# A change to a kernel

A Trainium2 kernel in raw Bass. Each change is traced through the code before it is run; then its result is given, and at the end why.

## The inputs

The reference program's inputs, by name, type and shape:

~~~text
x: float32 [1250, 512]
src: int32 [40000]
dst: int32 [40000]
edge_attr_128: float32 [40000, 128]
edge_weight: float32 [40000]
L0_gnn_wc: float32 [512, 512]
L0_gnn_wn: float32 [512, 512]
L0_gnn_bias: float32 [512]
L1_gnn_Wq: float32 [2, 512, 512]
L1_gnn_bq: float32 [2, 512]
L1_gnn_Wk: float32 [2, 512, 512]
L1_gnn_Wv: float32 [2, 512, 512]
L1_gnn_Wo: float32 [2, 512, 512]
L1_gnn_bo: float32 [2, 512]
L1_gnn_W1: float32 [2, 256, 512]
L1_gnn_b1: float32 [2, 256]
L1_gnn_W2: float32 [2, 512, 256]
L1_gnn_b2: float32 [2, 512]
L1_gnn_g1: float32 [2, 512]
L1_gnn_beta1: float32 [2, 512]
L1_gnn_g2: float32 [2, 512]
L1_gnn_beta2: float32 [2, 512]
L1_gnn_ln_g: float32 [512]
L1_gnn_ln_b: float32 [512]
L2_gnn_W: float32 [512, 512]
L2_gnn_b: float32 [512]
L3_gnn_W_edge: float32 [128, 512]
L3_gnn_b_edge: float32 [512]
L3_gnn_eps: float32 []
L3_gnn_W1: float32 [512, 1024]
L3_gnn_b1: float32 [1024]
L3_gnn_g1: float32 [1024]
L3_gnn_be1: float32 [1024]
L3_gnn_W2: float32 [1024, 512]
L3_gnn_b2: float32 [512]
L3_gnn_g2: float32 [512]
L3_gnn_be2: float32 [512]
L3_gnn_gA: float32 [512]
L3_gnn_bA: float32 [512]
L3_gnn_M1: float32 [512, 1024]
L3_gnn_M2: float32 [1024, 512]
L3_gnn_gB: float32 [512]
L3_gnn_bB: float32 [512]
~~~

## The kernel

This version passes the check below. Parts that the changes do not touch are left out, as marked.

~~~python
import concourse.bass as bass
from concourse import mybir
F32 = mybir.dt.float32
F32R = mybir.dt.float32r
F16 = mybir.dt.float16
BF16 = mybir.dt.bfloat16
I32 = mybir.dt.int32
U32 = mybir.dt.uint32
U16 = mybir.dt.uint16
ALU = mybir.AluOpType
ACT = mybir.ActivationFunctionType
AX = mybir.AxisListType.X
P = 128
N = 1250
D = 512
E = 40000
NB = -(-N // P)
NP = NB * P
# ... lines 19 to 22 left out
GT = 4
GE = GT * P
# ... lines 25 to 29 left out
NG = -(-(E // GE + NB) // 2) * 2
# ... lines 31 to 35 left out
DH = D // H
HP = H // 2
FF = 256
LAYERS = 2
ED = 128
# ... lines 41 to 44 left out
class Steps:
    def __init__(self, nc, eng, sem):
        self.sem, self.eng, self.n = nc.alloc_semaphore(sem) if isinstance(sem, str) else sem, eng, 0
# ... lines 48 to 55 left out
        self.nc, self.at, self.end = nc, start, end
    def take(self, name, shape, dt):
        size = {F32: 4, F32R: 4, I32: 4, U32: 4, F16: 2, BF16: 2, U16: 2}[dt]
        for n in shape[1:]:
            size *= n
        t = self.nc.alloc_sbuf_tensor_at(name, shape, dt, offset=self.at)
        self.at += -(-size // 32) * 32
        assert self.at <= self.end, (name, self.at, self.end)
        return t
# ... lines 65 to 86 left out
def gate(eng, sem, value, passed):
    eng.wait_ge(sem, value)
    eng.sem_inc(passed, 1)
# ... lines 90 to 93 left out
def constants(nc, k):
    made = nc.alloc_semaphore("const_made")
    with nc.Block() as block:
        @block.gpsimd
        def _(pool):
            pool.memset(k.ident[:], 0.0).then_inc(made, 1)
            pool.memset(k.before[:], 1.0).then_inc(made, 1)
            pool.memset(k.ones[:], 1.0).then_inc(made, 1)
            pool.wait_ge(made, 3)
            pool.affine_select(out=k.ident[:], in_=k.ident[:], compare_op=ALU.not_equal, fill=1.0,
                               base=0, pattern=[[-1, P]], channel_multiplier=1).then_inc(made, 1)
            pool.affine_select(out=k.before[:], in_=k.before[:], compare_op=ALU.is_gt, fill=0.0,
                               base=0, pattern=[[1, P]], channel_multiplier=-1).then_inc(made, 1)
            pool.iota(k.node_row[:], pattern=[[1, NP]], base=0, channel_multiplier=0,
                      allow_small_or_imprecise_dtypes=True).then_inc(made, 1)
            pool.iota(k.row128[:], pattern=[[1, P]], base=0, channel_multiplier=0,
                      allow_small_or_imprecise_dtypes=True).then_inc(made, 1)
            pool.iota(k.row128f[:], pattern=[[1, P]], base=0, channel_multiplier=0,
                      allow_small_or_imprecise_dtypes=True).then_inc(made, 1)
            pool.iota(k.groups_row[:], pattern=[[1, NG3]], base=0, channel_multiplier=0,
                      allow_small_or_imprecise_dtypes=True).then_inc(made, 1)
            pool.iota(k.pad_rows[:], pattern=[[0, 1]], base=0, channel_multiplier=1,
                      allow_small_or_imprecise_dtypes=True).then_inc(made, 1)
            pool.memset(k.ones16[:], 1.0).then_inc(made, 1)
            pool.wait_ge(made, 11)
            pool.tensor_copy(k.ident16[:], k.ident[:]).then_inc(made, 1)
            pool.tensor_scalar(k.pad_rows[:], k.pad_rows[:], float(last_rows(NB - 1)), 1.0, ALU.is_ge, ALU.mult).then_inc(made, 1)
            pool.wait_ge(made, 13)
def scatter_edges(pool, S, name, edge_pos, rec, stage, slots_dram, slots, scattered, prefilled):
    st_pos, st_rec = stage
    staged, passed = S(name + "_staged"), S(name + "_passed")
    pool.wait_ge(prefilled, 16)
    with pool.Fori(0, EC // 16) as i:
        for u in range(2):
            pool.tensor_copy(st_pos[:, u, :], edge_pos[:, bass.ds(i * 16 + 8 * u, 8)]).then_inc(staged, 1)
            pool.tensor_copy(st_rec[:, u, :], rec[:].rearrange("p c w -> p (c w)")[:, bass.ds(i * 64 + 32 * u, 32)]).then_inc(staged, 1)
# ... lines 130 to 136 left out
def sort_edges(nc, k, a):
    S = nc.alloc_semaphore
# ... lines 139 to 141 left out
    x_loaded, w_loaded, x_transposed, xt_copied = S("x_loaded"), S("w0_loaded"), S("x_transposed"), S("xt_copied")
# ... lines 143 to 164 left out
    with nc.Block() as block:
        T, OFF, TOT, GRP, GS, M = range(6)
        @block.sync
        def _(sp):
# ... lines 169 to 175 left out
            sp.dma_start(wc[:], a.L0_gnn_wc.rearrange("(c p) n -> p c n", p=P)).then_inc(w_loaded, 16)
            sp.dma_start(wn[:], a.L0_gnn_wn.rearrange("(c p) n -> p c n", p=P)).then_inc(w_loaded, 16)
# ... lines 178 to 189 left out
        def _(pool):
            pool.iota(k.rec[:, :, 3], pattern=[[1, EC]], base=0, channel_multiplier=EC,
                      allow_small_or_imprecise_dtypes=True).then_inc(id_made, 1)
            pool.wait_ge(id_made, 1)
            pool.wait_ge(pos_ready, 1)
            scatter_edges(pool, S, "scatter3", pos3, k.rec, stage, k.slots3_dram, P * NT3, scattered, prefilled)
# ... lines 196 to 284 left out
        def _(pe):
            def offsets(turn, nk):
                pe.wait_ge(totals_ready, turn)
                pe.matmul(ps_off[:, 0:nk], k.before[:], small[:, T, 0:nk], start=True, stop=True).then_inc(offsets_ready, 1)
# ... lines 289 to 297 left out
            pe.wait_ge(w_loaded, 32)
# ... lines 299 to 308 left out
        def _(act):
            for b in range(NB):
                act.wait_ge(x_transposed, b + 1)
                act.copy(xt[:, :, b * P:(b + 1) * P], ps_d[:, b % 4, :].rearrange("p (c n) -> p c n", c=KC)).then_inc(xt_copied, 1)
            for b in range(NB):
                act.wait_ge(dense_done, 2 * b + 2)
                act.copy(k.beta[:, b, :], ps_d[:, (2 * b + 1) % 4, :]).then_inc(dense_copied, 1)
def edge_matrices(nc, k):
    S = nc.alloc_semaphore
    acc_cleared, hots_built, chunk_done, added = S("acc_cleared"), S("hots_built"), S("chunk_done"), S("chunk_added")
    weighted, scattered = S("hots_weighted"), S("scattered1")
    slots_back, passed = S("slots_back"), S("slots_passed")
# ... lines 321 to 326 left out
    with nc.Block() as block:
        @block.gpsimd
        def _(pool):
            pool.memset(acc_a, 0.0).then_inc(acc_cleared, 1)
            scatter_edges(pool, S, "scatter1", k.pos, k.rec, stage, k.slots_dram, P * NT, scattered, k.prefilled1)
        @block.sync
        def _(sp):
            sp.wait_ge(scattered, 16 * EC)
            sp.dma_start(slots[:].rearrange("p t w -> p (t w)"), k.slots_dram.rearrange("(p t) w -> p (t w)", p=P)).then_inc(slots_back, 16)
            sp.wait_ge(slots_back, 16)
        @block.vector
        def _(dve):
            def build(g, u):
                for j in range(GT):
                    t = g * GT + j
                    dve.tensor_scalar(hot_dst[:, u, j, 0, :], k.row128[:], k.slot3_dst[:, bass.ds(t, 1)], None, ALU.is_equal).then_inc(hots_built, 1)
                for j in range(GT):
# ... lines 344 to 346 left out
                    last = dve.tensor_scalar(hot_src[:, u, j, 0:C3], k.node_row[:, 0:C3], k.slot3_src[:, bass.ds(t, 1)], None, ALU.is_equal)
                last.then_inc(hots_built, 1)
            def add(g, u):
                to = dve.value_load(k.place3[0:1, bass.ds(g, 1)], min_val=0, max_val=(NB - 1) * NP + 2 * C3)
                dve.wait_ge(added, g * 2 + 4)
                for c, acc in enumerate((acc_c, acc_a)):
                    dve.wait_ge(chunk_done, g * 2 + c + 5)
                    rows = acc[:, bass.ds(to, C3)]
                    dve.tensor_tensor(rows, k.bank[:, 2 * u + c, 0:C3], rows, ALU.add).then_inc(added, 1)
# ... lines 356 to 370 left out
        def _(act):
            with act.Fori(0, NG3 // 2) as i:
                for u in range(2):
                    g = i * 2 + u
                    act.wait_ge(chunk_done, g * 2 + 2)
                    for j in range(GT):
                        act.wait_ge(hots_built, g * (GT + 1) + j + 1)
                        for q in (1, 2):
                            last = act.activation(hot_dst[:, u, j, 1 + q, :], hot_dst[:, u, j, 0, :], ACT.Copy,
                                                  scale=k.slot_w[:, q, bass.ds(g * GT + j, 1)])
                    last.then_inc(weighted, 1)
        @block.tensor
        def _(pe):
            pe.sem_inc(chunk_done, 4)
# ... lines 385 to 397 left out
def transpose_weights_of_edges(nc, k):
    S = nc.alloc_semaphore
    transposed, copied, stored, summed = S("at_transposed"), S("at_copied"), S("at_stored"), S("deg_summed")
    r = Region(nc, k.acc_end, ARENA_END)
    rows = r.take("at_rows", [P, 2, NP], F32)
    with nc.Block() as block:
        @block.tensor
        def _(pe):
            for s in range(NB):
                if s >= 2:
                    pe.wait_ge(copied, s - 1)
                for b in range(NB):
                    t = pe.transpose(k.bank[:, 4 * (s % 2) + b // 4, b % 4 * P:(b % 4 + 1) * P], k.acc_a[:, b, s * P:(s + 1) * P], k.ident[:])
                t.then_inc(transposed, 1)
        @block.scalar
        def _(act):
            for s in range(NB):
                act.wait_ge(transposed, s + 1)
                if s >= 2:
                    act.wait_ge(stored, 16 * (s - 1))
                act.copy(rows[:, s % 2, 0:2 * 512].rearrange("p (b n) -> p b n", n=512), k.bank[:, 4 * (s % 2):4 * (s % 2) + 2, :])
                act.copy(rows[:, s % 2, 2 * 512:NP], k.bank[:, 4 * (s % 2) + 2, 0:NP - 2 * 512]).then_inc(copied, 1)
        @block.sync
        def _(sp):
            for s in range(NB):
                sp.wait_ge(copied, s + 1)
                sp.dma_start(k.at_dram[s * P:(s + 1) * P, :], rows[:, s % 2, :]).then_inc(stored, 16)
                sp.wait_ge(stored, 16 * (s + 1))
        @block.vector
        def _(dve):
            dve.tensor_reduce(k.deg[:], k.acc_a[:], axis=AX, op=ALU.add).then_inc(summed, 1)
            dve.wait_ge(summed, 1)
def layer0(nc, k):
    S = nc.alloc_semaphore
# ... lines 432 to 438 left out
    with nc.Block() as block:
# ... lines 440 to 462 left out
        def _(act):
            for s in range(NB):
                act.wait_ge(ct_transposed, s + 1)
                act.copy(k.ct[:, s, 0:2 * 512].rearrange("p (b n) -> p b n", n=512), k.bank[:, 3 * (s % 2):3 * (s % 2) + 2, :])
                act.copy(k.ct[:, s, 2 * 512:NP], k.bank[:, 3 * (s % 2) + 2, 0:NP - 2 * 512]).then_inc(ct_copied, 1)
            act.wait_ge(var_ready, 1)
            act.sqrt(norm.dev[:], norm.var[:]).then_inc(dev_ready, 1)
            for b in range(NB):
                act.wait_ge(x1t_done, b + 1)
                act.copy(k.x1t[:, :, b * P:(b + 1) * P], k.bank[:, b % 4, :].rearrange("p (c n) -> p c n", c=KC)).then_inc(x1t_copied, 1)
# ... lines 473 to 495 left out
        def _(sp):
            for b in range(NB):
                sp.wait_ge(x1_ready, b + 1)
                sp.dma_start(k.x1_dram[b * P:(b + 1) * P, :], y[:, b, :]).then_inc(x1_stored, 16)
            sp.wait_ge(x1_stored, 16 * NB)
WIDE = (0, C3, 2 * C3)
# ... lines 502 to 505 left out
def project(nc, k, a, l, at):
    S = at.sem
    w_loaded, w_turned, w_copied = [S(f"wqkv_loaded{j}") for j in range(3)], S("wqkv_turned"), S("wqkv_copied")
# ... lines 509 to 512 left out
    split, saved = S("qk_split"), S("qk_saved")
# ... lines 514 to 516 left out
    whole = r.take("qk_whole", [P, 2, NP], F32)
    high, low = r.take("qk_high", [P, 2, NP], F32R), r.take("qk_low", [P, 2, NP], F32R)
    weights = (a.L1_gnn_Wq, a.L1_gnn_Wk, a.L1_gnn_Wv)
    with nc.Block() as block:
        @block.sync
        def _(sp):
            row = 0
            for v, n in ((a.L1_gnn_bq, KC), (a.L1_gnn_bo, KC), (a.L1_gnn_g1, KC), (a.L1_gnn_beta1, KC), (a.L1_gnn_b1, FF // P),
                         (a.L1_gnn_b2, KC), (a.L1_gnn_g2, KC), (a.L1_gnn_beta2, KC)):
                sp.dma_start(at.vec_rows[row:row + n, :], v[bass.ds(l, 1), :].rearrange("l (c p) -> (l c) p", p=P)).then_inc(v_loaded, 16)
                row += n
            for j in range(3):
                if j >= 2:
                    sp.wait_ge(w_turned, (j - 1) * KC)
                sp.dma_start(w_rows[:, j % 2, :, :], weights[j][bass.ds(l, 1), :, :].rearrange("l (o p) i -> p (l o) i", p=P)).then_inc(w_loaded[j], 16)
            for n in range(2 * HP):
                sp.wait_ge(split, n + 1)
                sp.dma_start(k.qk_dram[2 * (n // HP), n % HP], high[:, n % 2, :].bitcast(F32)).then_inc(saved, 16)
                sp.dma_start(k.qk_dram[2 * (n // HP) + 1, n % HP], low[:, n % 2, :].bitcast(F32)).then_inc(saved, 16)
                sp.wait_ge(saved, 32 * (n + 1))
        @block.tensor
        def _(pe):
            pe.wait_ge(v_loaded, 16 * 8)
            pe.transpose(k.bank[:, 7, 0:at.NV], at.vec_rows[0:at.NV, :], k.ident[0:at.NV, 0:at.NV]).then_inc(v_turned, 1)
            def turn(j):
                pe.wait_ge(w_loaded[j], 16)
# ... lines 543 to 571 left out
        def _(act):
            def copy_weights(j):
                for c in range(KC):
# ... lines 575 to 577 left out
                    act.copy(w_in[:, j % 2, c, :], k.bank[:, (j * KC + c) % 2, :]).then_inc(w_copied, 1)
# ... lines 579 to 581 left out
            for n in range(12):
                act.wait_ge(q_done, n + 1)
                if n % 3 == 0 and n >= 6:
                    act.wait_ge(split, n // 3 - 1)
# ... lines 586 to 588 left out
            for n in range(12):
                act.wait_ge(k_done, n + 1)
                if n % 3 == 0:
                    act.wait_ge(split, n // 3 + 3)
                act.copy(whole[:, n // 3 % 2, WIDE[n % 3]:WIDE[n % 3] + C3], k.bank[:, 2 + n % 4, 0:C3]).then_inc(k_copied, 1)
        @block.vector
        def _(dve):
# ... lines 596 to 602 left out
            for n in range(2 * HP):
                dve.wait_ge(q_copied if n < HP else k_copied, 3 * (n % HP) + 3)
                if n >= 2:
                    dve.wait_ge(saved, 32 * (n - 1))
                me.then(dve.tensor_copy(high[:, n % 2, :], whole[:, n % 2, :]))
                dve.tensor_tensor(low[:, n % 2, :], whole[:, n % 2, :], high[:, n % 2, :].bitcast(F32), ALU.subtract).then_inc(split, 1)
# ... lines 609 to 615 left out
def score_plan():
    plan = [("max", 0, b) for b in range(NB)] + [("turn", 0)]
    for h in range(H):
        b = 0
        for j in range(NB):
            plan.append(("exp", h, j))
            if h + 1 < H and j >= 2:
                for _ in range((2, 2, 2, 2, 1, 1, 0, 0)[j - 2]):
                    plan.append(("max", h + 1, b))
                    b += 1
# ... lines 626 to 632 stand in the diff
    st_done, exp_done, p_ready, pv_done, pv_copied = S("st_done"), S("exp_done"), S("p_ready"), S("pv_done"), S("pv_copied")
    head_done = S("head_done")
    NPT = 3
    r = Region(nc, at.temps, k.tail - 4 * KC * NP)
    keys, queries = r.take("keys", [P, 2, NP], F32R), r.take("queries", [P, 2, NP], F32R)
    q_low = r.take("q_low", [P, NP], F32R)
# ... lines 639 to 641 left out
    parts = r.take("m_parts", [P, NB, 3], BF16)
    mt = r.take("mt", [3, 2, NP], BF16)
    pt = r.take("pt", [P, NPT, NP], F32)
    raw = r.take("raw", [P, W3], F32)
    inv = r.take("inv_s", [P, W3], F32)
    plan = score_plan()
    turns, bank_of = [], {}
    for item in plan:
        for c in range(2 if item[0] == "turn" else 3):
# ... lines 651 to 656 stand in the diff
                u, p = h % 2, h // 2
                own, other, rows = DH * u, DH * (1 - u), slice(DH * u, DH * (u + 1))
                if h >= 2:
                    sp.wait_ge(st_done, 3 * NB * (h - 1))
                for j, (to, kind) in enumerate(((keys[own:own + DH, u, :], 2), (keys[other:other + DH, u, :], 3),
                                                (queries[own:own + DH, u, :], 0), (queries[other:other + DH, u, :], 0),
                                                (q_low[own:own + DH, :], 1))):
                    sp.dma_start(to.bitcast(F32), k.qk_dram[kind, p, rows, :]).then_inc(loaded[u][j], 16)
        @block.tensor
        def _(pe):
# ... lines 667 to 674 left out
            def maximum(h, b):
                u = h % 2
                own = slice(DH * u, DH * (u + 1))
# ... lines 678 to 680 left out
                for at0, wide in CHUNKS:
                    to = k.bank[:, next_bank("max"), 0:wide]
                    pe.matmul(to, queries[:, u, b * P:(b + 1) * P], keys[:, u, at0:at0 + wide], start=True, stop=False)
                    pe.matmul(to, q_low[own, b * P:(b + 1) * P], keys[own, u, at0:at0 + wide], start=False, stop=True).then_inc(scored, 1)
            def turn(h):
                pe.wait_ge(max_ready, h + 1)
                for i in range(2):
                    to = k.bank[0:3, next_bank("turn"), :].bitcast(BF16)
                    for b in range(5):
                        t = pe.transpose(to[:, b * P:(b + 1) * P], parts[:, 5 * i + b, :], k.ident16[:])
                    t.then_inc(max_turned, 1)
            def scores(h, j):
                u = h % 2
                own = slice(DH * u, DH * (u + 1))
                if j == 0:
                    pe.wait_ge(max_copied, 2 * (h + 1))
                for at0, wide in CHUNKS:
                    to = k.bank[:, next_bank("exp"), 0:wide]
                    pe.matmul(to, keys[:, u, j * P:(j + 1) * P], queries[:, u, at0:at0 + wide], start=True, stop=False)
                    pe.matmul(to, keys[own, u, j * P:(j + 1) * P], q_low[own, at0:at0 + wide], start=False, stop=False)
                    pe.matmul(to, k.ones16[:], mt[:, u, at0:at0 + wide], start=False, stop=False)
                    for b in range(wide // P):
                        m = pe.matmul(to[:, b * P:(b + 1) * P], k.mask[:, at0 // P + b, j * P:(j + 1) * P], k.ident16[:],
# ... lines 704 to 727 left out
        def _(act):
            def copy_out(h):
# ... lines 730 to 732 left out
                act.copy(raw[:].rearrange("p (c n) -> p c n", c=3), k.bank[:, RING:RING + 3, 0:C3]).then_inc(pv_copied, 1)
# ... lines 734 to 743 left out
        def _(dve):
# ... lines 745 to 755 left out
            def negate(h):
# ... lines 757 to 759 left out
                for q in range(3):
                    last = dve.tensor_copy(parts[:, :, q], m1[:])
# ... lines 762 to 765 left out
                last.then_inc(max_ready, 1)
# ... lines 767 to 792 left out
def finish_layer(nc, k, a, l, at):
    S = at.sem
    w_loaded, w_turned, w_copied = [S(f"wo12_loaded{j}") for j in range(3)], S("wo12_turned"), S("wo12_copied")
# ... lines 796 to 798 left out
    rows = r.take("wo12_rows", [P, KC, D], F32)
# ... lines 800 to 807 left out
    with nc.Block() as block:
        @block.sync
        def _(sp):
            for j, (w, n, m) in enumerate(((a.L1_gnn_Wo, KC, D), (a.L1_gnn_W1, FP, D), (a.L1_gnn_W2, KC, FF))):
                if j:
                    sp.wait_ge(w_turned, 4 * j)
                sp.dma_start(rows[:, 0:n, 0:m], w[bass.ds(l, 1), :, :].rearrange("l (o p) i -> p (l o) i", p=P)).then_inc(w_loaded[j], 16)
        @block.tensor
        def _(pe):
            for n, (j, c, o, to) in enumerate(turns):
                if c == 0:
                    pe.wait_ge(w_loaded[j], 16)
                if n >= 2:
                    pe.wait_ge(w_copied, n - 1)
                turned(pe, k, n % 2, rows, c, o).then_inc(w_turned, 1)
            pe.wait_ge(w_copied, len(turns))
            n = 0
            def product(w, x, inputs, outputs, done, free):
                nonlocal_n = [0]
                for o in range(outputs):
                    for c in range(3):
# ... lines 829 to 831 left out
                        for i in range(inputs):
                            last = pe.matmul(k.bank[:, 2 + m % 4, 0:C3], w[:, i, o * P:(o + 1) * P], x[:, i, WIDE[c]:WIDE[c] + C3],
                                             start=(i == 0), stop=(i == inputs - 1))
                        last.then_inc(done, 1)
# ... lines 836 to 842 left out
        def _(act):
            for n, (j, c, o, to) in enumerate(turns):
                act.wait_ge(w_turned, n + 1)
                act.copy(to, k.bank[:, n % 2, 0:o * P]).then_inc(w_copied, 1)
            act.wait_ge(var_ready, 1)
            act.sqrt(norm.dev[:], norm.var[:]).then_inc(dev_ready, 1)
            for n in range(3 * FP):
                act.wait_ge(h_done, n + 1)
                c = WIDE[n % 3]
                act.activation(hid[:, n // 3, c:c + C3], k.bank[:, 2 + n % 4, 0:C3], ACT.Relu,
                               bias=at.vec[:, at.B1 + n // 3:at.B1 + n // 3 + 1]).then_inc(h_copied, 1)
            act.wait_ge(var_ready, 2)
            act.sqrt(norm.dev[:], norm.var[:]).then_inc(dev_ready, 1)
        @block.vector
        def _(dve):
            me = Steps(nc, dve, at.sem("finish_dve"))
            def add_and_norm(done, added, bias, gain, beta, turn):
# ... lines 860 to 872 left out
                me.then(dve.tensor_tensor(shift[:], at.vec[:, beta:beta + KC], shift[:], ALU.subtract))
# ... lines 874 to 878 left out
def layer1(nc, k, a):
    at = Names()
    at.sems = []
    def sem(name):
        at.sems.append(nc.alloc_semaphore(name))
        return at.sems[-1]
    at.sem = sem
    at.BO, at.G1, at.BETA1, at.B1, at.B2, at.G2, at.BETA2, at.NV = 4, 8, 12, 16, 18, 22, 26, 30
    r = Region(nc, k.shared_end, k.tail - 4 * KC * NP)
    at.agg = r.take("agg_t", [P, HP, NP], F32)
    at.val = r.take("val", [P, NB, HP, 3 * DH], F32)
    at.vec_rows = r.take("vec_rows", [at.NV, P], F32)
    at.vec = r.take("vec", [P, at.NV], F32)
    at.bq = r.take("bq8", [P, KC], F32)
# ... lines 893 to 899 stand in the diff
            def _(pool):
                for s in at.sems:
                    pool.sem_clear(s)
def layer2(nc, k, a):
    S = nc.alloc_semaphore
    turned_back, z_copied, x1_loaded, rows_loaded, w_loaded, at_loaded = (
# ... lines 906 to 912 left out
    z = r.take("z", [P, NB, D], F32)
    xt = r.take("x2t", [P, KC, NP], F32)
    h = r.take("h_scaled", [P, NB, D], F32)
    w = r.take("w_l2", [P, KC, D], F32)
    part = r.take("l2_part", [P, 2, D], F32)
    gain, shift, bias, b_edge = (r.take(n, [P, D], F32) for n in ("ln_g_row", "ln_b_row", "l2_b_row", "b_edge_row"))
# ... lines 919 to 922 left out
    with nc.Block() as block:
        @block.sync
        def _(sp):
            sp.dma_start(x[:], k.x1_dram.rearrange("(b p) f -> p b f", p=P)).then_inc(x1_loaded, 16)
            for j, (row, v) in enumerate(((shift, a.L1_gnn_ln_b), (gain, a.L1_gnn_ln_g), (bias, a.L2_gnn_b), (b_edge, a.L3_gnn_b_edge))):
                sp.dma_start(row[:], row_of(v)).then_inc(rows_loaded[j], 16)
            sp.dma_start(w[:], a.L2_gnn_W.rearrange("(c p) n -> p c n", p=P)).then_inc(w_loaded, 16)
            sp.dma_start(weights[:], k.at_dram.rearrange("(b p) n -> p b n", p=P)).then_inc(at_loaded, 16)
            for b in range(NB):
                sp.wait_ge(table_ready, b + 1)
                sp.dma_start(k.table_dram[b * P:(b + 1) * P, :], z[:, b, :]).then_inc(table_stored, 16)
            sp.wait_ge(table_stored, 16 * NB)
        @block.gpsimd
        def _(pool):
            pool.wait_ge(x1_loaded, 16)
            pool.wait_ge(rows_loaded[0], 16)
            for b in range(NB):
                pool.tensor_tensor(x[:, b, :], x[:, b, :], shift[:], ALU.add).then_inc(x1b_ready, 1)
            pool.wait_ge(rows_loaded[2], 16)
            for b in range(NB):
                pool.wait_ge(x2_ready, b + 1)
                pool.tensor_tensor(x[:, b, :], z[:, b, :], bias[:], ALU.add).then_inc(x2b_ready, 1)
            pool.wait_ge(rows_loaded[3], 16)
            for b in range(NB):
                pool.wait_ge(x3_ready, b + 1)
                pool.tensor_tensor(z[:, b, :], x[:, b, :], b_edge[:], ALU.add).then_inc(table_ready, 1)
        @block.tensor
        def _(pe):
            for b in range(NB):
                if b >= 4:
                    pe.wait_ge(z_copied, b - 3)
                for c in range(KC):
                    t = pe.transpose(k.bank[:, b % 4, c * P:(c + 1) * P], k.x1t[:, c, b * P:(b + 1) * P], k.ident[:])
# ... lines 956 to 963 left out
            pe.wait_ge(w_loaded, 16)
# ... lines 965 to 980 left out
        def _(act):
            for b in range(NB):
                act.wait_ge(turned_back, b + 1)
                act.copy(z[:, b, :], k.bank[:, b % 4, :]).then_inc(z_copied, 1)
            act.wait_ge(deg_ready, 1)
            act.sqrt(root[:], root[:]).then_inc(deg_root, 1)
            for j in range(2):
                act.wait_ge(var_ready, j + 1)
                act.sqrt(norms[j].dev[:], norms[j].var[:]).then_inc(dev_ready, 1)
            for b in range(NB):
                act.wait_ge(x2t_done, b + 1)
                act.copy(xt[:, :, b * P:(b + 1) * P], k.bank[:, b % 4, :].rearrange("p (c n) -> p c n", c=KC)).then_inc(x2t_copied, 1)
            act.wait_ge(var_ready, 3)
            act.sqrt(norms[2].dev[:], norms[2].var[:]).then_inc(dev_ready, 1)
# ... lines 995 to 1030 left out
            norms[2].variance(dve, me, var_ready)
            dve.wait_ge(dev_ready, 3)
            norms[2].invert(dve, me)
            for b in range(NB):
                norms[2].apply(dve, b, x[:, b, :]).then_inc(x3_ready, 1)
def edge_messages(nc, k, a):
# ... lines 1037 to 1096 stand in the diff
            with pe.Fori(0, NG // 2 - 1) as i:
                embed(i, 1)
                turn(i + 1, 0)
                collect(i, 0)
                embed(i + 1, 0)
                turn(i + 1, 1)
                collect(i, 1)
            embed(NG // 2 - 1, 1)
            collect(NG // 2 - 1, 0)
            collect(NG // 2 - 1, 1)
        @block.scalar
# ... lines 1108 to 1126 stand in the diff
                copy_turned(i + 1, 1)
            relu(NG // 2 - 1, 0)
# ... lines 1129 to 1140 stand in the diff
                last.then_inc(hot_ready, 1)
            def add_sum(i, u):
                g = i * 2 + u
                to = dve.value_load(k.blk[0:1, bass.ds(g, 1)], min_val=0, max_val=NB - 1) * D
                dve.wait_ge(summed, g + 1)
                dve.wait_ge(agg_added, g + 2)
                rows = agg[:, bass.ds(to, D)]
# ... lines 1148 to 1155 stand in the diff
                add_sum(i, 0)
                one_hot(i + 1, 0)
                add_x(i + 1, 0)
# ... lines 1159 to 1164 stand in the diff
    S = nc.alloc_semaphore
    eps_loaded, w_loaded, rows_loaded = S("eps_loaded"), S("w31_loaded"), S("rows31_loaded")
    h_ready, h_turned, h_copied, wide_done, wide_added = S("h3_ready"), S("h3_turned"), S("h3_copied"), S("wide_done"), S("wide_added")
    var_ready, dev_ready, scaled, gelu_done, g_turned, g_copied = (
        S("wide_var_ready"), S("wide_dev_ready"), S("wide_scaled"), S("wide_gelu"), S("wide_turned"), S("wide_copied"))
    r = Region(nc, k.agg_end, ARENA_END)
# ... lines 1171 to 1178 left out
    with nc.Block() as block:
        @block.sync
        def _(sp):
            sp.dma_start(one_eps[:], row_of(a.L3_gnn_eps)).then_inc(eps_loaded, 16)
            sp.dma_start(w[:], a.L3_gnn_W1.rearrange("(c p) n -> p c n", p=P)).then_inc(w_loaded, 16)
            for row, v in ((bias, a.L3_gnn_b1), (gain, a.L3_gnn_g1), (shift, a.L3_gnn_be1)):
                sp.dma_start(row[:], row_of(v)).then_inc(rows_loaded, 16)
        @block.tensor
        def _(pe):
            for b in range(NB):
# ... lines 1189 to 1191 left out
                for c in range(KC):
                    t = pe.transpose(k.bank[:, b % 2, c * P:(c + 1) * P], h[:, b, c * P:(c + 1) * P], k.ident[:])
                t.then_inc(h_turned, 1)
            pe.wait_ge(w_loaded, 16)
            for b in range(NB):
# ... lines 1197 to 1199 left out
                for o in range(2):
                    for c in range(KC):
                        m = pe.matmul(k.bank[:, 4 + 2 * (b % 2) + o, :], ht[:, c, b * P:(b + 1) * P], w[:, c, o * D:(o + 1) * D],
                                      start=(c == 0), stop=(c == KC - 1))
                m.then_inc(wide_done, 1)
            for b in range(NB):
# ... lines 1206 to 1208 left out
                for c in range(2 * KC):
                    t = pe.transpose(k.bank[:, 2 * (b % 2) + c // 4, c % 4 * P:(c % 4 + 1) * P], wide[:, b, c * P:(c + 1) * P], k.ident[:])
                t.then_inc(g_turned, 1)
        @block.scalar
        def _(act):
            for b in range(NB):
                act.wait_ge(h_turned, b + 1)
                act.copy(ht[:, :, b * P:(b + 1) * P], k.bank[:, b % 2, :].rearrange("p (c n) -> p c n", c=KC)).then_inc(h_copied, 1)
            act.wait_ge(var_ready, 1)
            act.sqrt(norm.dev[:], norm.var[:]).then_inc(dev_ready, 1)
            for b in range(NB + 1):
# ... lines 1220 to 1222 left out
                if b:
                    act.wait_ge(g_turned, b)
                    act.copy(k.wide_t[:, :, (b - 1) * P:b * P], k.bank[:, 2 * ((b - 1) % 2):2 * ((b - 1) % 2) + 2, :]
# ... lines 1226 to 1246 left out
def narrow(nc, k, a, second, out):
    S, which = nc.alloc_semaphore, "ab"[second]
    w_loaded, rows_loaded, done, added = S("w32_loaded" + which), S("rows32_loaded" + which), S("narrow_done" + which), S("narrow_added" + which)
# ... lines 1250 to 1254 left out
    rows = [r.take(f"row32{which}{j}", [P, D], F32) for j in range(5)]
# ... lines 1256 to 1260 left out
    with nc.Block() as block:
        @block.sync
        def _(sp):
            sp.dma_start(w[:], matrix.rearrange("(c p) n -> p c n", p=P)).then_inc(w_loaded, 16)
            for row, v in zip(rows, vectors):
                sp.dma_start(row[:], row_of(v)).then_inc(rows_loaded, 16)
            if second:
                for b in range(NB):
                    sp.wait_ge(result, b + 1)
                    n = last_rows(b)
                    sp.dma_start(out[b * P:b * P + n, :], y[0:n, b, :]).then_inc(stored, 16)
                sp.wait_ge(stored, 16 * NB)
        @block.tensor
        def _(pe):
            pe.wait_ge(w_loaded, 16)
            for b in range(NB):
                if b >= 4:
                    pe.wait_ge(added, b - 3)
                for c in range(2 * KC):
                    m = pe.matmul(k.bank[:, b % 4, :], k.wide_t[:, c, b * P:(b + 1) * P], w[:, c, :], start=(c == 0), stop=(c == 2 * KC - 1))
                m.then_inc(done, 1)
        @block.scalar
        def _(act):
            act.wait_ge(var_ready, 1)
            act.sqrt(norms[0].dev[:], norms[0].var[:]).then_inc(dev_ready, 1)
            if not second:
                for b in range(NB):
                    act.wait_ge(scaled, b + 1)
                    act.activation(y[:, b, :], y[:, b, :], ACT.Gelu).then_inc(gelu_done, 1)
            act.wait_ge(var_ready, 2)
            act.sqrt(norms[1].dev[:], norms[1].var[:]).then_inc(dev_ready, 1)
        @block.vector
        def _(dve):
# ... lines 1294 to 1317 left out
            for b in range(NB):
                if second:
                    norms[1].apply(dve, b, y[:, b, :]).then_inc(result, 1)
                else:
                    me.then(dve.scalar_tensor_tensor(k.agg[:, b, :], y[:, b, :], norms[1].mean_var[:, b, 0:1], rows[3][:], ALU.subtract, ALU.mult))
                    dve.scalar_tensor_tensor(k.agg[:, b, :], k.agg[:, b, :], norms[1].dev[:, b:b + 1], rows[4][:], ALU.mult, ALU.add).then_inc(result, 1)
            dve.wait_ge(result, NB)
def widen_again(nc, k, a):
    S = nc.alloc_semaphore
    w_loaded, h_turned, h_copied, done, gelu_done = S("m1_loaded"), S("ha_turned"), S("ha_copied"), S("m_done"), S("m_gelu")
# ... lines 1328 to 1330 left out
    with nc.Block() as block:
        @block.sync
        def _(sp):
            sp.dma_start(w[:], a.L3_gnn_M1.rearrange("(c p) n -> p c n", p=P)).then_inc(w_loaded, 16)
        @block.tensor
        def _(pe):
            for b in range(NB):
                if b >= 2:
                    pe.wait_ge(h_copied, b - 1)
                for c in range(KC):
                    t = pe.transpose(k.bank[:, b % 2, c * P:(c + 1) * P], k.agg[:, b, c * P:(c + 1) * P], k.ident[:])
                t.then_inc(h_turned, 1)
            pe.wait_ge(w_loaded, 16)
# ... lines 1344 to 1352 left out
        def _(act):
            for b in range(NB):
                act.wait_ge(h_turned, b + 1)
                act.copy(ht[:, :, b * P:(b + 1) * P], k.bank[:, b % 2, :].rearrange("p (c n) -> p c n", c=KC)).then_inc(h_copied, 1)
            for n in range(2 * KC * 3):
                o, c = n // 3, WIDE[n % 3]
                act.wait_ge(done, n + 1)
                act.activation(k.wide_t[:, o, c:c + C3], k.bank[:, 2 + n % 6, 0:C3], ACT.Gelu).then_inc(gelu_done, 1)
            act.wait_ge(gelu_done, 2 * KC * 3)
class Names:
    pass
def program(nc, a, out):
    k = Names()
    k.slots_dram = nc.dram_tensor("slots_dram", (P * NT, REC), F32).ap()
    k.slots3_dram = nc.dram_tensor("slots3_dram", (P * NT3, REC), F32).ap()
# ... lines 1368 to 1373 stand in the diff
    k.ident = r.take("ident", [P, P], F32)
    k.before = r.take("before", [P, P], F32)
    k.ones = r.take("ones", [P, P], F32)
    k.node_row = r.take("node_row", [P, NP], F16)
    k.row128 = r.take("row128", [P, P], F16)
    k.row128f = r.take("row128f", [P, P], F32)
    k.groups_row = r.take("groups_row", [P, NG3], F32)
    k.blk = r.take("blk", [1, NG], I32)
    k.slot_dst = r.take("slot_dst", [P, NT], F32)
    k.src_idx = r.take("src_idx", [P, NT], U32)
    k.id_idx = r.take("id_idx", [P, NT], U32)
# ... lines 1385 to 1390 left out
    k.alpha = r.take("alpha", [P, NB, D], F32)
    k.beta = r.take("beta", [P, NB, D], F32)
    k.rec, k.pos = r.take("rec", [P, EC, REC], F32), r.take("pos", [P, EC], U32)
    k.slot3_src, k.slot3_dst = r.take("slot3_src", [P, NT3], F32), r.take("slot3_dst", [P, NT3], F32)
    k.slot_w = r.take("slot_w", [P, 4, NT3], F32)
    k.place3, k.blk_f = r.take("place3", [1, NG3], I32), r.take("blk_f", [1, NG], F32)
    k.prefilled1 = nc.alloc_semaphore("slots1_prefilled")
# ... lines 1398 to 1416 left out
    k.x3 = r.take("x3", [P, NB, D], F32)
    k.x3_end = r.at
    layer2(nc, k, a)
    k.agg = r.take("agg", [P, NB, D], F32)
# ... lines 1421 to 1428 left out
_INS = ["x", "src", "dst", "edge_attr_128", "edge_weight", "L0_gnn_wc", "L0_gnn_wn", "L0_gnn_bias",
# ... lines 1430 to 1448 left out
~~~

## The check

Each version is built for the chip and then run in the instruction-level simulator with its race detector on. The run must end, and the outputs must be finite and agree with the reference within bounds. A version can fail by a data race, a semaphore race, a deadlock, NaN or inf, wrong values, a read of memory that it has not written, or a refusal by the build. The simulator fills memory that was never written with NaN and refuses most reads of bytes that still belong to an earlier tile.

## Change 1, to the kernel above

~~~diff
--- before.py
+++ after.py
@@ -626,7 +626,47 @@
         if h + 1 < H:
             plan.append(("turn", h + 1))
     return plan
-def attend(nc, k, at):
+def gather_edge_features(pool, S, r, k, a, l):
+    staged, made, passed = S("ids_staged"), S("parts_made"), S("features_passed")
+    got, saved = [S(f"features_got{u}") for u in range(2)], [S(f"features_saved{u}") for u in range(2)]
+    idx = r.take("ids", [P, 2, GT], U32)
+    rows = r.take("feature_rows", [P, 2, GT * ED], F32)
+    parts = r.take("feature_parts", [P, 2, 2, GT * ED], F32R)
+    first = l * (NG // LAYERS)
+    def gather(i, u):
+        g = i * 2 + u
+        pool.tensor_copy(idx[:, u, :], k.id_idx[:, bass.ds((first + g) * GT, GT)]).then_inc(staged, 1)
+        gate(pool, staged, g + 1, passed)
+        for j in range(GT):
+            pool.indirect_dma_start(out=rows[:, u, j * ED:(j + 1) * ED], out_offset=None, in_=a.edge_attr_128,
+                                    in_offset=bass.IndirectOffsetOnAxis(ap=idx[:, u, j:j + 1], axis=0)).then_inc(got[u], 16)
+    def split(i, u, first=False):
+        g = i * 2 + u
+        gate(pool, got[u], i * (16 * GT) + 16 * GT, passed)
+        if not first:
+            gate(pool, saved[u], i * 16, passed)
+        pool.tensor_copy(parts[:, u, 0, :], rows[:, u, :]).then_inc(made, 1)
+        gate(pool, made, g * 2 + 1, passed)
+        pool.tensor_tensor(parts[:, u, 1, :], rows[:, u, :], parts[:, u, 0, :].bitcast(F32), ALU.subtract).then_inc(made, 1)
+        gate(pool, made, g * 2 + 2, passed)
+        pool.dma_start(k.features_dram[bass.ds((first + g) * P, P), :], parts[:, u, :, :].rearrange("p q n -> p (q n)").bitcast(F32)).then_inc(saved[u], 16)
+    gather(0, 0)
+    gather(0, 1)
+    split(0, 0, True)
+    gather(1, 0)
+    split(0, 1, True)
+    with pool.Fori(1, NG // LAYERS // 2 - 1) as i:
+        gather(i, 1)
+        split(i, 0)
+        gather(i + 1, 0)
+        split(i, 1)
+    last = NG // LAYERS // 2 - 1
+    gather(last, 1)
+    split(last, 0)
+    split(last, 1)
+    for u in range(2):
+        pool.wait_ge(saved[u], 16 * (last + 1))
+def attend(nc, k, a, l, at):
     S = at.sem
     loaded = [[S(f"tile{u}{j}_loaded") for j in range(5)] for u in range(2)]
     scored, maxed, max_ready, max_turned, max_copied = S("scored"), S("maxed"), S("max_ready"), S("max_turned"), S("max_copied")
@@ -651,6 +691,9 @@
             bank_of[item + (c,)] = len(turns) % RING
             turns.append(item)
     with nc.Block() as block:
+        @block.gpsimd
+        def _(pool):
+            gather_edge_features(pool, S, r, k, a, l)
         @block.sync
         def _(sp):
             for h in range(H):
@@ -893,7 +936,7 @@
     at.temps = r.at
     with nc.Fori(0, LAYERS) as l:
         project(nc, k, a, l, at)
-        attend(nc, k, at)
+        attend(nc, k, a, l, at)
         finish_layer(nc, k, a, l, at)
         with nc.Block() as block:
             @block.gpsimd
@@ -1037,60 +1080,71 @@
     S = nc.alloc_semaphore
     w_loaded, staged, got_x, got_e = S("we_loaded"), S("idx_staged"), [S(f"got_x{u}") for u in range(2)], [S(f"got_e{u}") for u in range(2)]
     passed, turned_e, e_copied, emb_done, added_x, relu_done = S("msg_pool_passed"), S("e_turned"), S("e_copied"), S("emb_done"), S("added_x"), S("relu_done")
-    hot_ready, summed, agg_added, agg_cleared = S("hot_ready"), S("msgs_summed"), S("agg_added"), S("agg_cleared")
+    low_done, w_split = S("low_done"), S("we_split")
+    hot_ready, summed, agg_added = S("hot_ready"), S("msgs_summed"), S("agg_added")
     r = Region(nc, k.agg_end, ARENA_END)
-    idx = r.take("st_idx", [P, 2, 2, GT], U32)
+    idx = r.take("st_idx", [P, 2, GT], U32)
     xg = r.take("x_got", [P, 2, GT, D], F32)
-    ea = r.take("edge_got", [P, 2, GT, ED], F32)
-    et = r.take("edge_turned", [P, 2, GT * P], F32)
-    msg = r.take("msg", [P, 2, GT, D], F32)
-    hot = r.take("hot_t", [P, 2, GT, P], F32)
+    ea = r.take("edge_got", [P, 2, 2, GT, ED], F32R)
+    et = r.take("edge_turned", [P, 2, 2, GT * P], F32R)
+    msg = r.take("msg", [P, GT, D], F32)
+    high, low = r.take("msg_high", [P, 2, GT, D], F32R), r.take("msg_low", [P, 2, GT, D], F32R)
+    hot = r.take("hot_t", [P, 2, GT, P], F32R)
     we = r.take("w_edge", [ED, D], F32)
+    w_high, w_low = r.take("w_edge_high", [ED, D], F32R), r.take("w_edge_low", [ED, D], F32R)
+    ident_r = r.take("ident_r", [P, P], F32R)
     agg = k.agg[:].rearrange("p b f -> p (b f)")
     with nc.Block() as block:
         @block.sync
         def _(sp):
+            def load(i, u):
+                sp.dma_start(ea[:, u].rearrange("p q j n -> p (q j n)").bitcast(F32),
+                             k.features_dram[bass.ds((i * 2 + u) * P, P), :]).then_inc(got_e[u], 16)
             sp.dma_start(we[:], a.L3_gnn_W_edge).then_inc(w_loaded, 16)
+            load(0, 0)
+            load(0, 1)
+            with sp.Fori(1, NG // 2) as i:
+                for u in range(2):
+                    sp.wait_ge(turned_e, (i * 2 + u) * 2 - 2)
+                    load(i, u)
         @block.gpsimd
         def _(pool):
             with pool.Fori(0, NG // 2) as i:
                 for u in range(2):
                     g = i * 2 + u
                     gate(pool, added_x, (g + 1) * GT, passed)
-                    gate(pool, turned_e, g + 1, passed)
-                    pool.tensor_copy(idx[:, u, 0, :], k.src_idx[:, bass.ds(g * GT, GT)]).then_inc(staged, 1)
-                    pool.tensor_copy(idx[:, u, 1, :], k.id_idx[:, bass.ds(g * GT, GT)]).then_inc(staged, 1)
-                    gate(pool, staged, g * 2 + 2, passed)
-                    for j in range(GT):
-                        pool.indirect_dma_start(out=ea[:, u, j, :], out_offset=None, in_=a.edge_attr_128,
-                                                in_offset=bass.IndirectOffsetOnAxis(ap=idx[:, u, 1, j:j + 1], axis=0)).then_inc(got_e[u], 16)
+                    pool.tensor_copy(idx[:, u, :], k.src_idx[:, bass.ds(g * GT, GT)]).then_inc(staged, 1)
+                    gate(pool, staged, g + 1, passed)
                     for j in range(GT):
                         pool.indirect_dma_start(out=xg[:, u, j, :], out_offset=None, in_=k.table_dram,
-                                                in_offset=bass.IndirectOffsetOnAxis(ap=idx[:, u, 0, j:j + 1], axis=0)).then_inc(got_x[u], 16)
+                                                in_offset=bass.IndirectOffsetOnAxis(ap=idx[:, u, j:j + 1], axis=0)).then_inc(got_x[u], 16)
         @block.tensor
         def _(pe):
             def turn(i, u):
-                pe.wait_ge(got_e[u], i * (16 * GT) + 16 * GT)
-                pe.wait_ge(e_copied, i * 2 + u + 1)
-                for j in range(GT):
-                    t = pe.transpose(k.bank[:, u, j * P:(j + 1) * P], ea[:, u, j, :], k.ident[:])
-                t.then_inc(turned_e, 1)
+                pe.wait_ge(got_e[u], i * 16 + 16)
+                for q in range(2):
+                    for j in range(GT):
+                        t = pe.matmul(k.bank[:, q, j * P:(j + 1) * P], ea[:, u, q, j, :], ident_r[:], start=True, stop=True)
+                    t.then_inc(turned_e, 1)
             def embed(i, u):
                 g = i * 2 + u
-                pe.wait_ge(e_copied, g + 3)
+                pe.wait_ge(e_copied, g * 2 + 2)
                 for j in range(GT):
                     pe.wait_ge(added_x, g * GT + GT + j + 1)
-                    pe.matmul(k.bank[:, 2 + j, :], et[:, u, j * P:(j + 1) * P], we[:], start=True, stop=True).then_inc(emb_done, 1)
+                    to, at = k.bank[:, 2 + j, :], slice(j * P, (j + 1) * P)
+                    pe.matmul(to, et[:, u, 0, at], w_high[:], start=True, stop=False)
+                    pe.matmul(to, et[:, u, 0, at], w_low[:], start=False, stop=False)
+                    pe.matmul(to, et[:, u, 1, at], w_high[:], start=False, stop=True).then_inc(emb_done, 1)
             def collect(i, u):
                 g = i * 2 + u
                 pe.wait_ge(hot_ready, g + 1)
                 pe.wait_ge(agg_added, g + 1)
                 for j in range(GT):
-                    pe.wait_ge(relu_done, g * GT + j + 1)
-                    m = pe.matmul(k.bank[:, 6 + u, :], hot[:, u, j, :], msg[:, u, j, :], start=(j == 0), stop=(j == GT - 1))
+                    pe.wait_ge(low_done, g * GT + j + 1)
+                    pe.matmul(k.bank[:, 6 + u, :], hot[:, u, j, :], high[:, u, j, :], start=(j == 0), stop=False)
+                    m = pe.matmul(k.bank[:, 6 + u, :], hot[:, u, j, :], low[:, u, j, :], start=False, stop=(j == GT - 1))
                 m.then_inc(summed, 1)
-            pe.sem_inc(turned_e, 2)
-            pe.wait_ge(w_loaded, 16)
+            pe.wait_ge(w_split, 3)
             turn(0, 0)
             embed(0, 0)
             turn(0, 1)
@@ -1108,19 +1162,25 @@
         def _(act):
             def copy_turned(i, u, first=False):
                 g = i * 2 + u
-                act.wait_ge(turned_e, g + 3)
                 if not first:
                     act.wait_ge(emb_done, (g - 1) * GT)
-                act.copy(et[:, u, :], k.bank[:, u, :]).then_inc(e_copied, 1)
-            def relu(i, u):
+                for q in range(2):
+                    act.wait_ge(turned_e, g * 2 + q + 1)
+                    act.copy(et[:, u, q, :], k.bank[:, q, :]).then_inc(e_copied, 1)
+            def relu(i, u, first=False):
                 g = i * 2 + u
+                if not first:
+                    act.wait_ge(summed, g - 1)
                 for j in range(GT):
                     act.wait_ge(added_x, g * GT + 2 * GT + j + 1)
-                    act.activation(msg[:, u, j, :], msg[:, u, j, :], ACT.Relu).then_inc(relu_done, 1)
-            act.sem_inc(e_copied, 2)
+                    act.activation(high[:, u, j, :], msg[:, j, :], ACT.Relu).then_inc(relu_done, 1)
             copy_turned(0, 0, True)
             copy_turned(0, 1, True)
-            with act.Fori(0, NG // 2 - 1) as i:
+            relu(0, 0, True)
+            copy_turned(1, 0)
+            relu(0, 1, True)
+            copy_turned(1, 1)
+            with act.Fori(1, NG // 2 - 1) as i:
                 relu(i, 0)
                 copy_turned(i + 1, 0)
                 relu(i, 1)
@@ -1129,12 +1189,21 @@
             relu(NG // 2 - 1, 1)
         @block.vector
         def _(dve):
-            def add_x(i, u):
+            def lower(g, u, j):
+                dve.wait_ge(relu_done, g * GT + j + 1)
+                dve.scalar_tensor_tensor(low[:, u, j, :], msg[:, j, :], 0.0, high[:, u, j, :].bitcast(F32), ALU.max, ALU.subtract).then_inc(low_done, 1)
+            def add_x(i, u, first=False):
                 g = i * 2 + u
                 dve.wait_ge(got_x[u], i * (16 * GT) + 16 * GT)
                 for j in range(GT):
                     dve.wait_ge(emb_done, g * GT + j + 1)
-                    dve.tensor_tensor(msg[:, u, j, :], k.bank[:, 2 + j, :], xg[:, u, j, :], ALU.add).then_inc(added_x, 1)
+                    if not first:
+                        dve.wait_ge(low_done, g * GT - GT + j + 1)
+                    dve.tensor_tensor(msg[:, j, :], k.bank[:, 2 + j, :], xg[:, u, j, :], ALU.add).then_inc(added_x, 1)
+                    if j >= 2:
+                        lower(g, u, j - 2)
+                    elif not first:
+                        lower(g - 1, 1 - u, j + 2)
             def one_hot(i, u):
                 for j in range(GT):
                     last = dve.tensor_scalar(hot[:, u, j, :], k.row128f[:], k.slot_dst[:, bass.ds((i * 2 + u) * GT + j, 1)], None, ALU.is_equal)
@@ -1148,8 +1217,13 @@
                 dve.tensor_tensor(rows, k.bank[:, 6 + u, :], rows, ALU.add).then_inc(agg_added, 1)
             dve.sem_inc(added_x, 2 * GT)
             dve.memset(agg, 0.0).then_inc(agg_added, 2)
+            dve.tensor_copy(ident_r[:], k.ident[:]).then_inc(w_split, 1)
+            dve.wait_ge(w_loaded, 16)
+            dve.tensor_copy(w_high[:], we[:]).then_inc(w_split, 1)
+            dve.wait_ge(w_split, 2)
+            dve.tensor_tensor(w_low[:], we[:], w_high[:].bitcast(F32), ALU.subtract).then_inc(w_split, 1)
             one_hot(0, 0)
-            add_x(0, 0)
+            add_x(0, 0, True)
             one_hot(0, 1)
             add_x(0, 1)
             with dve.Fori(0, NG // 2 - 1) as i:
@@ -1159,6 +1233,8 @@
                 add_sum(i, 1)
                 one_hot(i + 1, 1)
                 add_x(i + 1, 1)
+            lower(NG - 1, 1, GT - 2)
+            lower(NG - 1, 1, GT - 1)
             add_sum(NG // 2 - 1, 0)
             add_sum(NG // 2 - 1, 1)
 def widen(nc, k, a):
@@ -1368,6 +1444,7 @@
     k.at_dram = nc.dram_tensor("at_dram", (NP, NP), F32).ap()
     k.table_dram = nc.dram_tensor("table_dram", (NP, D), F32).ap()
     k.qk_dram = nc.dram_tensor("qk_dram", (4, HP, P, NP), F32).ap()
+    k.features_dram = nc.dram_tensor("features_dram", (NG * P, 2 * GT * ED), F32).ap()
     k.x1_dram = nc.dram_tensor("x1_dram", (NP, D), F32).ap()
     k.bank = nc.alloc_psum_tensor("bank", [P, 8, 512], F32)
     r = Region(nc, ARENA, ARENA_END)
~~~

### Trace

1. The diff, hunk by hunk.
 - `gather_edge_features` is new. It adds semaphores `staged`, `made`, `passed`, `got[0..1]`, `saved[0..1]`, SBUF `idx`, `rows`, `parts`, and DMA writes into `k.features_dram`.
 - `attend` takes `a, l` and gains a gpsimd block. `layer1` passes them.
 - `edge_messages`: the edge gather is replaced by sync loads from `features_dram`. `ea`, `et`, `high`, `low`, `w_high`, `w_low` and `ident_r` are F32R. `msg` loses its `u` axis. Banks 0 and 1 now hold the high and low turned parts.
 - ScalarE and VectorE sides: `relu` writes `high`, `lower` writes `low`, and new waits use `low_done`.
 - `program`: `features_dram` of shape `(NG*P, 2*GT*ED)`.

2. Constants. E // GE = 40000 // 512 = 78 and NB = 10, so NG = 88. NG // LAYERS = 44 groups per layer, giving i from 0 to 21, and `last` = 21. `features_dram` has 88 blocks of 128 rows. The row width is 2*4*128 = 1024, equal to the flattened `parts[:, u, :, :]`.

3. Counts in the gather. The order is gather g = 0, 1, 2, then in the loop 3, 4, and so on. `gate(pool, staged, g + 1, passed)` therefore meets 1, 2, 3 in turn. `made` meets g*2+1 and g*2+2 because the splits run in g order. `got[u]` needs i*64+64: four gathers of 16 per trip, and `gather(i+1, 0)` follows `split(i, 0)`, which has passed the count before. The loop `Fori(1, 21)` ends at i = 20 with `gather(21, 0)`, and the tail does `gather(21, 1)` and both splits. The counts agree.

4. Buffer reuse in the gather. `rows[:, 0]` is refilled by `gather(1, 0)` after `split(0, 0, True)` passed `made` 2, so both reads of it are over. `parts[:, u]` is rewritten at i after `saved[u]` >= i*16, the number of earlier saves on that side. Both are ordered.

5. Where does each split write? The destination is `k.features_dram[bass.ds((first + g) * P, P), :]`. The outer line is `first = l * (NG // LAYERS)`, but the signature is `def split(i, u, first=False)`. Inside `split` the name `first` is the parameter, so it is a flag worth 0 or 1 and not the layer's offset. `gather` has no such parameter and reads the right offset.
 - `split(0, 0, True)`: g = 0, block 1.
 - `split(0, 1, True)`: g = 1, block 2.
 - `split(1, 0)`, first trip of the loop: g = 2, block 2.
 - `split(1, 1)`: block 3, and so on to `split(21, 1)`: g = 43, block 43.
 In the layer with l = 1 the same blocks 1 to 43 are written again. Block 0 and blocks 44 to 87 are never written.

6. Are the two writes of block 2 ordered? The DMA of `split(0, 1, True)` increments `saved[1]`. Between it and the DMA of `split(1, 0)` the pool runs `gather(1, 1)`, which waits only on `staged`, and then the gates on `got[0]`, `saved[0]` >= 16 and `made`. None waits for `saved[1]`; the first such wait is `gate(pool, saved[1], 16, passed)` in `split(1, 1)`, after the second write has been issued. Both come from the gpsimd queue, but the Trainium skill's DMA page says two DMAs through the same engine and queue are not ordered in their writes, and that only the completion semaphore orders them. So two full writes of the same DRAM rows are unordered, with different data.

7. Does the other layer add a race? The closing `pool.wait_ge(saved[u], 16 * (last + 1))` expects 22 saves per side, which is what is issued, so the second layer's rewrites follow finished writes. `at.sem` names are cleared by the pool at the end of each layer. No further conflict there.

8. The reader. `load(0, 0)` fetches block 0, which no line writes, and from block 44 on the loads also fetch unwritten rows. In the simulator these rows hold NaN. This certain second fault comes much later, after `layer1` and `layer2`.

9. Sync and TensorE counts in `edge_messages`. `load(i, u)` waits `turned_e` >= 2g-2; group g-2 ends at 2(g-2)+2 = 2g-2, so `ea[:, u]` is free. At g = 2 the value is 2. `turn(0, 1)` rewrites banks 0 and 1 after `embed(0, 0)` waited `e_copied` >= 2, and `turn(1, 0)` after `embed(0, 1)` waited 4. Bank reuse holds.

10. `et[:, u]` reuse: `emb_done` >= (g-1)*GT covers group g-2. Bank 2+j reuse: `added_x` starts at 8, so g*4+4+j+1 means group g-1's add of j is done.

11. Is there a cycle through `low_done`? At `add_x(0, 1)`, j = 0 needs `low_done` 1, which `lower(0, 0, 0)` gave at j = 2 of the first group. After j = 0 comes `lower(0, 0, 2)` and after j = 1 `lower(0, 0, 3)`, so j = 2 finds 3. `collect(0, 0)` needs 4, reached within `add_x(0, 1)`, whose `embed(0, 1)` comes earlier on TensorE. `relu(1, 0)` needs `summed` >= 1, from that collect. At the end the two trailing `lower(NG - 1, 1, ...)` calls bring the count to 352 before the last sums. No cycle appears.

12. `high[:, u]` is rewritten after `summed` >= g-1, the end of group g-2's collect; `low` is written after `relu_done` and so follows it. `w_low` waits `w_split` >= 2, and TensorE waits 3.

13. Space and legality. `edge_messages` now takes 84512 bytes; the limits of that region and of `attend`'s are in lines left out. The DMAs of `parts` and `ea` bitcast to F32 on the SBUF side, so none casts. GpSimd touches SBUF only.

14. Weighing. The shadowed `first` gives two faults: the unordered double write of block 2 in the first layer, present on every schedule because no wait orders it, and the later read of unwritten rows, which would bring NaN. The double write is met first. The forecast is a data race on `features_dram`; should the detector take the queue as ordered, the unwritten rows would still fail the run.

Verdict before the run: it fails with a data race (chance of passing: 3 in 100).

### Result

The version failed with a data race.

~~~text
RaceCondition: Single-core race (core 0)
WRITE(features_dram) without proper synchronization with prior op WRITE(features_dram) that updates features_saved1 to 16, but this WRITE only waited on features_saved1 >= 0. Both are SDMA packets (numbered per (queue, engine) ring, over the whole run, in the order their producers registered them): prior is packets on SWDGE queue 0 (qPoolDynamic) engines 0,1,2,3,4,5,6,7,8,9,10,11,12,13,14,15 (#653 on engine 0); current is packets on SWDGE queue 0 (qPoolDynamic) engines 0,1,2,3,4,5,6,7,8,9,10,11,12,13,14,15 (#658 on engine 0): same ring (engine 0), but no packet from #653 up to (not including)  [cut]
Prior Instruction I-2722 :  PL DMACopy out=[dt.float32@features_dram_set+262144:[[1024, 128], [1, 1024]]] in=[dt.float32@feature_parts_2635_set+1024:[[2048, 128], [1, 1024]]] queue=qPoolDynamic mode=Copy oob_is_err=True cce_op=AluOpType.bypass single_packet=False ant_dge_precooked=False  update:S[features_saved1]+=16
Current Instruction I-2785 :  PL DMACopy out=[dt.float32@features_dram_set:R[Pool_tmp_2783][[1024, 128], [1, 1024]], R64[Pool_bcreg1_lo:Pool_bcreg1_hi]] in=[dt.float32@feature_parts_2635_set:[[2048, 128], [1, 1024]], R64[Pool_bcreg1_lo:Pool_bcreg1_hi]] queue=qPoolDynamic mode=Copy oob_is_err=True cce_op=AluOpType.bypass single_packet=False ant_dge_precooked=False  update:S[features_saved0]+=16
~~~

## Trying a fix

Step 5 found it: the flag `first` of `split` hides the layer's offset. The message's prior write, `features_dram` at +262144 = 2 * 128 * 1024, is block 2 from `split(0, 1, True)`, raising `features_saved1` to 16; the current one, from the loop's `split(i, 0)`, raises `features_saved0`. A repair needs distinct names.

~~~diff
--- before.py
+++ after.py
@@ -641,8 +641,8 @@
             pool.indirect_dma_start(out=rows[:, u, j * ED:(j + 1) * ED], out_offset=None, in_=a.edge_attr_128,
                                     in_offset=bass.IndirectOffsetOnAxis(ap=idx[:, u, j:j + 1], axis=0)).then_inc(got[u], 16)
-    def split(i, u, first=False):
+    def split(i, u, fresh=False):
         g = i * 2 + u
         gate(pool, got[u], i * (16 * GT) + 16 * GT, passed)
-        if not first:
+        if not fresh:
             gate(pool, saved[u], i * 16, passed)
         pool.tensor_copy(parts[:, u, 0, :], rows[:, u, :]).then_inc(made, 1)
~~~

With the flag renamed, `first` in the store is l * 44, so the layers write blocks 0 to 43 and 44 to 87, each once, and every block that `load` reads is written. The counts of both loops were traced and agree. What remains is a second fault behind the first: the space of regions whose limits are left out, the rewritten pipeline of `edge_messages`, or the register arithmetic of the store's address. These are modest risks. Chance of passing: 82 in 100.

The patched version deadlocked.

~~~text
DeadlockException: Deadlock detected!
simulate(): machine quiescent with 5 timeline(s) still parked — deadlock:
  The program has branches, so an instruction said to be still to come may never run.
  Core 0: PL is stuck at I-2851 (DMACopy, kernel.py:652): it waits for descriptor-ring space: Sem196 is 160 and must be >= 512.
  Core 0: PE is stuck at I-7613 (EventSemaphore, just before kernel.py:504): barrier_Pool_Activation_PE_DVE_SP_release (Sem97) is 0 and must be >= 1. PL I-2616 (EventSemaphore, just before kernel.py:638) adds 4 on each pass of its loop, and PL is stuck in that loop at I-2851; 10 more instructions would add to it.
[cut]
~~~

### A second try, on top of the first

The first fault is gone: no race on `features_dram` is reported, and a deadlock that it hid now shows. PL waits at the store of `split` (I-2851) for ring space: Sem196 is 160 and must reach 512. One layer makes 22 saves a side, 22 * 16 = 352, and 352 + 160 = 512. So Sem196 is likely a `saved` semaphore in the second layer, ten saves in: the ring's accounting runs on over both layers, while `layer1` clears each semaphore of `at.sem` in between. PE merely waits at the barrier; the rest is cut. `got` counts Pool DMAs and is cleared likewise. This repair leaves both uncleared, allocated as the other Pool DMAs' printed semaphores are, and adds the earlier layer's 22 turns to every wait on them. The compute semaphores may stay cleared.

~~~diff
--- before.py
+++ after.py
@@ -627,11 +627,12 @@
             plan.append(("turn", h + 1))
     return plan
-def gather_edge_features(pool, S, r, k, a, l):
+def gather_edge_features(nc, pool, S, r, k, a, l):
     staged, made, passed = S("ids_staged"), S("parts_made"), S("features_passed")
-    got, saved = [S(f"features_got{u}") for u in range(2)], [S(f"features_saved{u}") for u in range(2)]
+    got, saved = [nc.alloc_semaphore(f"features_got{u}") for u in range(2)], [nc.alloc_semaphore(f"features_saved{u}") for u in range(2)]
     idx = r.take("ids", [P, 2, GT], U32)
     rows = r.take("feature_rows", [P, 2, GT * ED], F32)
     parts = r.take("feature_parts", [P, 2, 2, GT * ED], F32R)
     first = l * (NG // LAYERS)
+    earlier = l * (NG // LAYERS // 2)
     def gather(i, u):
         g = i * 2 + u
@@ -643,7 +644,7 @@
     def split(i, u, fresh=False):
         g = i * 2 + u
-        gate(pool, got[u], i * (16 * GT) + 16 * GT, passed)
+        gate(pool, got[u], (earlier + i) * (16 * GT) + 16 * GT, passed)
         if not fresh:
-            gate(pool, saved[u], i * 16, passed)
+            gate(pool, saved[u], (earlier + i) * 16, passed)
         pool.tensor_copy(parts[:, u, 0, :], rows[:, u, :]).then_inc(made, 1)
         gate(pool, made, g * 2 + 1, passed)
@@ -666,5 +667,5 @@
     split(last, 1)
     for u in range(2):
-        pool.wait_ge(saved[u], 16 * (last + 1))
+        pool.wait_ge(saved[u], (earlier + last + 1) * 16)
 def attend(nc, k, a, l, at):
     S = at.sem
@@ -694,5 +695,5 @@
         @block.gpsimd
         def _(pool):
-            gather_edge_features(pool, S, r, k, a, l)
+            gather_edge_features(nc, pool, S, r, k, a, l)
         @block.sync
         def _(sp):
~~~

The DMA semaphores now only grow, so a ring-space wait for 512 is met by 352 + 160. The waits keep pace: `saved` ends each layer at 352 and 704, `got` at 1408 and 2816. The number of semaphores is unchanged. New risks are wait values built from both loop variables, and faults in the unrun `edge_messages` behind this one. The exact sum of 512 speaks for the cause. Chance of passing: 80 in 100.

The patched version passed the check.

The first run confirms the renamed flag for the race only; the second, that the patched version no longer deadlocks. It was not run on a chip. The patch cures both faults, adds no order and gives up no part of the change. That Sem196 belongs to a `saved` semaphore rests on the sum 512, as no message names it. `got` and `saved` were changed together, so neither hunk is proven alone.

## Why change 1 failed

The rule that decides the race comes from the Trainium skill's DMA page: sharing an engine and a queue does not order two DMA writes, and the completion semaphore does. Before the change nothing could break it here. The edge rows were gathered straight from `edge_attr_128` into SBUF, so they were not stored back to DRAM in rows that a flag could shift.

The second fault has a rule that is inferred from the deadlock's numbers and that the passing run agrees with. In the simulator a DMA from the Pool queue may wait for room in the descriptor ring, and that wait counts an earlier DMA's semaphore on across a `sem_clear`. If such a semaphore is set back between turns of an outer loop, a later wait of this kind may never be met. What a chip does there was not tried. Before the change `attend` had no Pool block, and the printed DMAs on semaphores of `at.sem` were issued by the sync engine.

A chip would be harmed by the shadowed name in either write order (not run): blocks land in the wrong rows, and blocks 0 and 44 to 87 are read unwritten.

The trace in hindsight. The forecast was right about the race. Step 5 decided it by seeing that the parameter `first` replaces the layer's offset, and step 6 then found no wait on `saved[1]` between the two writes. The recounts hold: 88 groups, 44 per layer, 352 for `low_done`, 84512 bytes. Step 14's doubt whether the detector takes the queue as ordered is settled: it does not for this pair.

Step 7 fell short. It noted that the semaphores of `at.sem` are cleared at the end of each layer and found no further conflict, which holds for the waits in the code but not for the ring-space wait of the Pool queue's DMAs. That gave the deadlock once the name was mended. The unwritten rows of step 8 are absent from the patched version, where the offset and `g` cover all 88 blocks; the failing run stopped before reaching them. Step 13 left the space limits open because their lines are left out; the patched version, with the same regions, was built and passed.

To carry over. When a nested function gains a flag parameter, check whether its name hides an outer variable used in an address, then list the blocks each call writes and look for a completion wait between any two DMAs that land on the same rows. When Pool DMAs move into a loop that clears its semaphores, keep theirs out of the clearing and let their wait values grow with the outer loop.
